# A change to a kernel

A Trainium2 kernel in raw Bass for eight cores. Each change is traced through the code before it is run; then its result is given, and at the end why.

## The inputs

The reference program's inputs, by name, type and shape, before any split over the cores:

~~~text
L0_attn_x: float32 [8, 2048, 1024]
L0_attn_Wq: float32 [1024, 1024]
L0_attn_Wk: float32 [1024, 256]
L0_attn_Wv: float32 [1024, 256]
L0_attn_Wo: float32 [1024, 1024]
L0_ffn_router_weight: float32 [16, 1024]
L0_ffn_e_bias: float32 [16]
L0_ffn_gate_w: float32 [16, 512, 1024]
L0_ffn_up_w: float32 [16, 512, 1024]
L0_ffn_down_w: float32 [16, 1024, 512]
L0_ffn_sh_gate_w: float32 [1024, 1024]
L0_ffn_sh_up_w: float32 [1024, 1024]
L0_ffn_sh_down_w: float32 [1024, 1024]
L1_attn_W_qkv: float32 [1024, 3072]
L1_attn_b_qkv: float32 [3072]
L1_attn_W_out: float32 [1024, 1024]
L1_attn_b_out: float32 [1024]
L1_ffn_w_gate: int32 [3072, 1024]
L1_ffn_w_up: int32 [3072, 1024]
L1_ffn_w_down: int32 [1024, 3072]
~~~

## The kernel

This version passes the check below. Parts that the changes do not touch are left out, as marked.

~~~python
import numpy as np
import ml_dtypes
import concourse.bass as bass
import concourse.mybir as mybir
from concourse.bass_utils import run_bass_kernel_spmd
F32 = mybir.dt.float32
F32R = mybir.dt.float32r
BF16 = mybir.dt.bfloat16
I32 = mybir.dt.int32
AF = mybir.ActivationFunctionType
ALU = mybir.AluOpType
AX = mybir.AxisListType
D = 1024
T = 2048
NCORE = 8
HD = 64
TC = 512
NTC = T // TC
NHC = D // 128
EPS = 1e-5
NE = 16
NXP = NE + 2
FF1 = 3072
NIC1 = FF1 // 128
DQ = 1.0 / 127.0
L0_PAIRS = [(0, 4), (1, 5), (2, 6), (3, 7), (8, 12), (9, 13), (10, 14), (11, 15)]
def build_program():
# ... lines 28 to 58 left out
    cmask = dt("cmask", [128, 4 * TC], BF16, kind="ExternalInput").ap()
# ... lines 60 to 62 left out
    A16 = 55296
    A32 = 5120
    C_ID, C_EB, C_BQK, C_BOUT, C_EPS = 0, 128, 144, 160, 168
    B_R2T, B_BR0, B_RWP = 0, 128, 256
    def sem(name):
        return nc.alloc_semaphore(name=name)
    def sems(name, n):
        return [nc.alloc_semaphore(name=f"{name}{i}") for i in range(n)]
# ... lines 71 to 89 left out
    c_tab, c_vw, c_bv = sems("c_tab", 2), sems("c_vw", 2), sem("c_bv")
    c_kw = [sems(f"c{l}_kw", 2) for l in range(2)]
    c_qw = [sems(f"c{l}_qw", 2) for l in range(2)]
# ... lines 93 to 95 left out
    c_ms, c_kmm, c_kev = sems("c_ms", 2), sems("c_kmm", 2), sems("c_kev", 2)
    c_krot, c_krope = sem("c_krot"), sem("c_krope")
    c_vmm, c_vev = sems("c_vmm", 2), sems("c_vev", 2)
    c_qmm, c_qev, c_qrot, c_qr = sems("c_qmm", 2), sem("c_qev"), sem("c_qrot"), sems("c_qr", 2)
    c_s, c_exp, c_msk, c_av = sems("c_s", 2), sems("c_exp", 2), sem("c_msk"), sems("c_av", 2)
    c_oev, c_rcp, c_bc, c_nrm = sems("c_oev", 2), sems("c_rcp", 2), sems("c_bc", 2), sems("c_nrm", 2)
    c_opj, c_fuse = sems("c_opj", 2), sems("c_fuse", 2)
    with (
        nc.sbuf_tensor("xn_sb", [128, NHC * T], BF16) as xn_sb,
        nc.sbuf_tensor("g_sb", [128, NHC * T], BF16) as g_sb,
        nc.sbuf_tensor("a16t", [128, A16], BF16) as a16t,
        nc.sbuf_tensor("a32t", [128, A32], F32) as a32t,
        nc.sbuf_tensor("cst32", [128, 192], F32) as cst32,
        nc.sbuf_tensor("cst16", [128, 1280], BF16) as cst16,
        nc.sbuf_tensor("axr", [128, 2048], F32R) as axr,
        nc.sbuf_tensor("cstr", [128, 128], F32R) as cstr,
        nc.sbuf_tensor("oneh_sb", [16, 16 * 128], BF16) as oneh_sb,
        nc.psum_tensor("pst0", [128, 1024], F32) as pst0,
        nc.psum_tensor("pst1", [128, 1024], F32) as pst1,
        nc.psum_tensor("pb4", [128, 512], F32) as pb4,
        nc.psum_tensor("pb5", [128, 512], F32) as pb5,
        nc.psum_tensor("pb6", [128, 512], F32) as pb6,
        nc.psum_tensor("pb7", [128, 512], F32) as pb7,
        nc.Block() as block,
    ):
        pst = [pst0, pst1]
        pb = [pst0[:, 0:512], pst0[:, 512:1024], pst1[:, 0:512], pst1[:, 512:1024],
              pb4[:, :], pb5[:, :], pb6[:, :], pb7[:, :]]
# ... lines 124 to 140 left out
        def xn(hc, t0, n):
            return xn_sb[:, hc * T + t0: hc * T + t0 + n]
        class Att:
            def __init__(self, L):
# ... lines 145 to 159 left out
                o += 16 * 65 * self.nvh
                self.qa, self.qb = [o, o + TC], [o + 2 * TC, o + 3 * TC]
                o += 4 * TC
# ... lines 163 to 165 left out
                self.pt = [o, o + 2 * TC]
                o += 6 * TC
# ... lines 168 to 173 left out
                self.cs = self.cm = o
                o += 2 * T if L == 0 else 4 * TC
                self.nrm = A16 - 1024
                assert o <= A16 if L else o <= A16
                self.sums, self.rcf, self.rt = 0, 2 * TC, 4 * TC
                self.xin = [6 * TC, 7 * TC]
                self.xout = [8 * TC, 9 * TC]
# ... lines 181 to 185 left out
            def vcol(self, kc, h):
                a = self.vtm + kc * 65 * self.nvh + h * 65
                return a16t[:, a:a + 65]
            def heads(self, p):
                if self.L == 0:
                    return p // 4, 2 * (p // 4), 2 * (p // 4) + 1
                return p, 2 * p, 2 * p + 1
            def masked(self, qc):
                return 32 * qc
        atts = [Att(0), Att(1)]
        def avb(qi):
            return (pb4, pb5) if qi % 2 == 0 else (pb6, pb7)
        def pbo(fc):
            return pb6 if fc % 2 == 0 else pb5
# ... lines 200 to 215 left out
        def ffn_done(e, L):
            e.wait_ge(e_gev if L == 0 else f_gev, 8 * NTC)
            e.wait_ge(e_dn if L == 0 else f_d, NXP * NTC if L == 0 else 32)
# ... lines 219 to 230 left out
        def gate_src(e, half):
            return (l0_g2[e, half], l0_u2[e, half]) if e < NE else (l0_sg2[e - NE, half], l0_su2[e - NE, half])
        def down_src(e):
            return l0_d2[e] if e < NE else l0_sd2[e - NE]
# ... lines 235 to 265 left out
        def g_wo(g, a, grp):
            if grp >= 2:
                g.wait_ge(c_opj[a.L], 8 * (grp - 1))
            fc = grp % 8
            g.dma_start(out=a16t[:, a.wob[fc % 2]:a.wob[fc % 2] + 1024],
                        in_=a.wo[fc]).then_inc(c_wo[a.L][fc % 2], 16)
        def g_att(g, a):
            L = a.L
# ... lines 274 to 277 left out
            else:
                g.dma_start(out=a16t[:, a.cm:a.cm + 4 * TC], in_=cmask[:, :]).then_inc(c_tab[L], 16)
# ... lines 280 to 286 left out
            for qi in range(32):
# ... lines 288 to 294 left out
                if qc >= 1:
                    if p == 0:
                        g_wo(g, a, (qc - 1) * 8)
                    if p < 7:
                        g_wo(g, a, (qc - 1) * 8 + p + 1)
            for fc in range(8):
                g_wo(g, a, 24 + fc)
        def g_end(g):
            g.wait_ge(s_cst, 160)
            for L in range(2):
                g.wait_ge(c_wo[L][0], 16 * 16)
                g.wait_ge(c_wo[L][1], 16 * 16)
        @block.gpsimd
        def _(g):
            g_consts(g)
            g_norm(g, 0)
            g_experts(g)
            g_att(g, atts[0])
            g_norm(g, 1)
            g_ffn(g)
            g_att(g, atts[1])
            g_end(g)
# ... lines 317 to 341 left out
        def q_att(q, a):
            L = a.L
# ... lines 344 to 357 left out
        def _(q):
            q_norm(q, 0)
            q_experts(q)
            q_att(q, atts[0])
            q_norm(q, 1)
            q_att(q, atts[1])
            q.wait_ge(c_st8[1][0], 16 * 16)
            q.wait_ge(c_st8[1][1], 16 * 16)
# ... lines 366 to 493 left out
        def t_kv(t, a):
            L = a.L
            for c in range(a.nkv):
                t.wait_ge(c_kw[L][c % 2], 16 * (c // 2 + 1))
                for tc in range(NTC):
                    n = c * NTC + tc
                    if n:
                        t.wait_ge(c_kev[L], n)
                    for hc in range(NHC):
                        i = t.matmul(pb6[:, :], a16t[:, a.wqb[c % 2] + hc * 128:a.wqb[c % 2] + (hc + 1) * 128],
                                     xn(hc, tc * TC, TC), start=(hc == 0), stop=(hc == NHC - 1))
                    i.then_inc(c_kmm[L], 1)
                    if L == 0:
                        t.wait_ge(c_kev[0], n + 1)
                        if n:
                            t.wait_ge(c_krope, n)
                        t.matmul(pb7[:, :], cst16[:, B_R2T:B_R2T + 128], a16t[:, a.qt:a.qt + TC],
                                 start=True, stop=True).then_inc(c_krot, 1)
            t.wait_ge(c_vw[L], 16)
            if L == 0:
                t.wait_ge(c_krope, a.nkv * NTC)
            for tt in range(16):
                for hf in range(a.nhalf):
                    n = tt * a.nhalf + hf
                    if n:
                        t.wait_ge(c_vev[L], n)
                    for hc in range(NHC):
                        w0 = a.sh + hc * a.vwid + hf * 512
                        i = t.matmul(pb7[0:128, 0:a.wvw], xn(hc, tt * 128, 128), a16t[:, w0:w0 + a.wvw],
                                     start=(hc == 0), stop=(hc == NHC - 1))
                    i.then_inc(c_vmm[L], 1)
        def t_out_mm(t, a, grp, p2, qi):
            fc, qcd = grp % 8, grp // 8
            L = a.L
            if p2 == 0:
                t.wait_ge(c_wo[L][fc % 2], 16 * (grp // 2 + 1))
                t.wait_ge(c_nrm[L], qi)
                if grp >= 2:
                    t.wait_ge(c_fuse[L], grp - 1)
            t.matmul(pbo(fc)[:, :], a16t[:, a.wob[fc % 2] + p2 * 128:a.wob[fc % 2] + p2 * 128 + 128],
                     a16t[:, a.oall[qcd % 2] + p2 * TC:a.oall[qcd % 2] + (p2 + 1) * TC],
                     start=(p2 == 0), stop=(p2 == 7)).then_inc(c_opj[L], 1)
        def t_bc(t, a, qi):
            L = a.L
            va, vb = avb(qi)
            t.wait_ge(c_rcp[L], qi + 1)
            t.wait_ge(c_oev[L], qi + 1)
            t.matmul(va[:, :], cst16[:, B_BR0:B_BR0 + 128], a16t[:, a.nrm:a.nrm + TC], start=True, stop=True)
            t.matmul(vb[:, :], cst16[:, B_BR0:B_BR0 + 128], a16t[:, a.nrm + TC:a.nrm + 2 * TC],
                     start=True, stop=True).then_inc(c_bc[L], 1)
        def t_av(t, a, qi, kc):
            L = a.L
            qc, p = qi // 8, qi % 8
            kch, kva, kvb = a.heads(p)
            va, vb = avb(qi)
            if kc == 0:
                if qi >= 2:
                    t.wait_ge(c_nrm[L], qi - 1)
                if qi >= 9:
                    t.wait_ge(c_fuse[L], qi - 8)
            if L == 1 and kc >= 4 * qc:
                t.wait_ge(c_msk, 4 * qi + kc - 4 * qc + 1)
            else:
                t.wait_ge(c_exp[L], a.base[qi] + kc + 1)
            last = kc == a.nkc[qc] - 1
            pt = a.pt[kc % 2]
            t.matmul(va[0:65, :], a.vcol(kc, kva), a16t[:, pt:pt + TC], start=(kc == 0), stop=last)
            t.matmul(vb[0:65, :], a.vcol(kc, kvb), a16t[:, pt + TC:pt + 2 * TC],
                     start=(kc == 0), stop=last).then_inc(c_av[L], 1)
        def t_att(t, a):
            L = a.L
            ffn_done(t, L)
            t.wait_ge(c_ms[L], 1)
            t_kv(t, a)
            t.wait_ge(c_kev[L], a.nkv * NTC)
            t.wait_ge(c_vev[L], 16 * a.nhalf)
            for qi in range(32):
                qc, p = qi // 8, qi % 8
                wp = p % 2
                kch, kva, kvb = a.heads(p)
                base, nkc = a.base[qi], a.nkc[qc]
                t.wait_ge(c_qw[L][wp], 16 * (qi // 2 + 1))
                if qi:
                    t.wait_ge(c_exp[L], base)
                for hc in range(NHC):
                    i = t.matmul(pst1[:, 0:512], a16t[:, a.wqb[wp] + hc * 128:a.wqb[wp] + (hc + 1) * 128],
                                 xn(hc, qc * TC, TC), start=(hc == 0), stop=(hc == NHC - 1))
                i.then_inc(c_qmm[L], 1)
                if L == 0:
                    t.wait_ge(c_qev, qi + 1)
                    t.matmul(pst1[:, 512:1024], cst16[:, B_R2T:B_R2T + 128], a16t[:, a.qt:a.qt + TC],
                             start=True, stop=True).then_inc(c_qrot, 1)
                t.wait_ge(c_qr[L], qi + 1)
                grp = qi - 8
                done = 0
                for kc in range(nkc):
                    if kc >= 2:
                        t.wait_ge(c_exp[L], base + kc - 1)
                    k0 = a.kfm + kch * T + kc * 128
                    t.matmul(pst[kc % 2][:, 0:512], a16t[:, k0:k0 + 128], a16t[:, a.qa[wp]:a.qa[wp] + TC],
                             start=True, stop=True)
                    t.matmul(pst[kc % 2][:, 512:1024], a16t[:, k0:k0 + 128], a16t[:, a.qb[wp]:a.qb[wp] + TC],
                             start=True, stop=True).then_inc(c_s[L], 1)
                    if kc == 1 and qi:
                        t_bc(t, a, qi - 1)
                    if kc >= 1:
                        t_av(t, a, qi, kc - 1)
                    if grp >= 0 and kc >= 4:
                        for _ in range(2 if kc >= nkc - 2 else 1):
                            if done < 8:
                                t_out_mm(t, a, grp, done, qi)
                                done += 1
                t_av(t, a, qi, nkc - 1)
                while grp >= 0 and done < 8:
                    t_out_mm(t, a, grp, done, qi)
                    done += 1
            t_bc(t, a, 31)
            for grp in range(24, 32):
                for p2 in range(8):
                    t_out_mm(t, a, grp, p2, 32)
        @block.tensor
        def _(t):
            t.wait_ge(s_cst, 160)
            t_norm(t, 0)
            t_experts(t)
            t_att(t, atts[0])
            t_norm(t, 1)
            t_ffn(t)
            t_att(t, atts[1])
# ... lines 623 to 670 left out
        def s_rcp(s, a, qi):
            L = a.L
            va, vb = avb(qi)
            s.wait_ge(c_av[L], a.base[qi + 1])
            if qi:
                s.wait_ge(c_bc[L], qi)
            s.activation(a32t[0:1, a.rcf:a.rcf + TC], va[64:65, :], AF.Ln)
            s.activation(a32t[0:1, a.rcf + TC:a.rcf + 2 * TC], vb[64:65, :], AF.Ln)
            s.drain()
            s.activation(a16t[0:1, a.nrm:a.nrm + 2 * TC], a32t[0:1, a.rcf:a.rcf + 2 * TC],
                         AF.Exp, scale=-1.0).then_inc(c_rcp[L], 1)
        def s_att(s, a):
            L = a.L
            s.wait_ge(c_ms[L], 1)
            for qi in range(32):
                qc = qi // 8
                if qi:
                    s_rcp(s, a, qi - 1)
                for kc in range(a.nkc[qc]):
                    i = a.base[qi] + kc
                    s.wait_ge(c_s[L], i + 1)
                    if kc >= 2:
                        s.wait_ge(c_av[L], i - 1)
                    elif qi:
                        s.wait_ge(c_av[L], a.base[qi])
                    pt = a.pt[kc % 2]
                    s.activation(a16t[:, pt:pt + 2 * TC], pst[kc % 2][:, 0:1024], AF.Exp,
                                 scale=0.125).then_inc(c_exp[L], 1)
            s_rcp(s, a, 31)
        @block.scalar
        def _(s):
            s.wait_ge(s_cst, 160)
            s_norm(s, 0)
            s_experts(s)
            s_att(s, atts[0])
            s_norm(s, 1)
            s_ffn(s)
            s_att(s, atts[1])
        def v_norm(v, L):
            if L == 1:
                v.wait_ge(c_opj[0], 256)
                v.wait_ge(c_bc[0], 32)
# ... lines 713 to 750 left out
        def v_router(v, tc):
            def at(o, n):
                return a32t[:, o:o + n]
# ... lines 754 to 761 left out
            S = at(o_scb, 64)
# ... lines 763 to 765 left out
            GS, MID, LH = at(o_rs + 64, 16), at(o_rs + 80, 16), at(o_rs + 96, 16)
# ... lines 767 to 773 left out
            PH, PL = at(o_rs + 80, 8), at(o_rs + 96, 8)
# ... lines 775 to 848 left out
        def v_rope(v, a, ps, t0, outs, signal):
            v.tensor_tensor(a32t[:, a.rt:a.rt + TC], ps, a16t[:, a.cs + T + t0:a.cs + T + t0 + TC], ALU.mult)
            v.tensor_tensor(a32t[:, a.rt + TC:a.rt + 2 * TC], a16t[:, a.qt:a.qt + TC],
                            a16t[:, a.cs + t0:a.cs + t0 + TC], ALU.mult)
            v.drain()
            for o, p0, p1 in outs:
                i = v.tensor_tensor(a16t[p0:p1, o:o + TC], a32t[p0:p1, a.rt:a.rt + TC],
                                    a32t[p0:p1, a.rt + TC:a.rt + 2 * TC], ALU.add)
            i.then_inc(signal, 1)
            v.drain()
        def v_kv(v, a):
            L = a.L
            v.wait_ge(c_tab[L], 16)
            for c in range(a.nkv):
                for tc in range(NTC):
                    n = c * NTC + tc
                    o = a.kfm + c * T + tc * TC
                    v.wait_ge(c_kmm[L], n + 1)
                    if L == 0:
                        if n:
                            v.wait_ge(c_krot, n)
                        v.tensor_copy(a16t[:, a.qt:a.qt + TC], pb6[:, :]).then_inc(c_kev[0], 1)
                        v.wait_ge(c_krot, n + 1)
                        v_rope(v, a, pb7[:, :], tc * TC, [(o, 0, 128)], c_krope)
                    else:
                        v.tensor_scalar(a16t[:, o:o + TC], pb6[:, :], cst32[:, C_BQK + 8 + c:C_BQK + 9 + c],
                                        None, ALU.add).then_inc(c_kev[1], 1)
            if L == 1:
                v.wait_ge(c_bv, 16)
            nh = a.wvw // HD
            for tt in range(16):
                for hf in range(a.nhalf):
                    v.wait_ge(c_vmm[L], tt * a.nhalf + hf + 1)
                    d0 = a.vtm + tt * 65 * a.nvh + hf * 8 * 65
                    dst = a16t[:, d0:d0 + nh * 65].rearrange("p (h w) -> p h w", w=65)[:, :, 0:64]
                    src = pb7[0:128, 0:a.wvw].rearrange("p (h w) -> p h w", w=64)
                    if L == 1:
                        v.tensor_tensor(dst, src, a16t[:, a.bvb + hf * 512:a.bvb + hf * 512 + a.wvw].rearrange(
                            "p (h w) -> p h w", w=64), ALU.add).then_inc(c_vev[1], 1)
                    else:
                        v.tensor_copy(dst, src).then_inc(c_vev[0], 1)
        def v_oev(v, a, qi):
            L = a.L
            qc, p = qi // 8, qi % 8
            va, vb = avb(qi)
            blk = a.oall[qc % 2] + p * TC
            v.wait_ge(c_av[L], a.base[qi + 1])
            if qc >= 2 and p == 0:
                v.wait_ge(c_opj[L], 64 * (qc - 1))
            v.tensor_copy(a16t[0:64, blk:blk + TC], va[0:64, :])
            v.tensor_copy(a16t[64:128, blk:blk + TC], vb[0:64, :]).then_inc(c_oev[L], 1)
        def v_nrm(v, a, qi):
            L = a.L
            qc, p = qi // 8, qi % 8
            va, vb = avb(qi)
            blk = a.oall[qc % 2] + p * TC
            v.wait_ge(c_bc[L], qi + 1)
            v.tensor_tensor(a16t[0:64, blk:blk + TC], a16t[0:64, blk:blk + TC], va[0:64, :], ALU.mult)
            v.tensor_tensor(a16t[64:128, blk:blk + TC], a16t[64:128, blk:blk + TC], vb[64:128, :],
                            ALU.mult).then_inc(c_nrm[L], 1)
        def v_fuse(v, a, grp):
            L = a.L
            fc, qcd = grp % 8, grp // 8
            xp = fc % 2
            xo = a32t[:, a.xout[xp]:a.xout[xp] + TC]
            v.wait_ge(c_opj[L], 8 * (grp + 1))
            v.wait_ge(c_xl[L][xp], 16 * (grp // 2 + 1))
            if grp >= 2:
                v.wait_ge(c_st8[L][xp], 16 * (grp // 2))
            v.scalar_tensor_tensor(xo, pbo(fc)[:, :],
                                   cst32[:, C_BOUT + fc:C_BOUT + fc + 1] if L == 1 else 0.0,
                                   g_sb[:, fc * T + qcd * TC:fc * T + qcd * TC + TC], ALU.add, ALU.mult)
            v.drain()
            v.tensor_tensor(xo, xo, a32t[:, a.xin[xp]:a.xin[xp] + TC], ALU.add).then_inc(c_fuse[L], 1)
        def v_att(v, a):
            L = a.L
            ffn_done(v, L)
            for tt in range(16):
                v.memset(a16t[:, a.vtm + tt * 65 * a.nvh:a.vtm + (tt + 1) * 65 * a.nvh].rearrange(
                    "p (h w) -> p h w", w=65)[:, :, 64:65], 1.0)
            for i in range(2):
                v.memset(a16t[64:128, a.qa[i]:a.qa[i] + TC], 0.0)
                v.memset(a16t[0:64, a.qb[i]:a.qb[i] + TC], 0.0)
            v.memset(a16t[:, a.nrm:a.nrm + 2 * TC], 0.0).then_inc(c_ms[L], 1)
            v_kv(v, a)
            for qi in range(32):
                qc, p = qi // 8, qi % 8
                wp = p % 2
                v.wait_ge(c_qmm[L], qi + 1)
                if L == 0:
                    v.tensor_copy(a16t[:, a.qt:a.qt + TC], pst1[:, 0:512]).then_inc(c_qev, 1)
                    v.wait_ge(c_qrot, qi + 1)
                    if qi >= 2:
                        v.wait_ge(c_s[L], a.base[qi - 1])
                    v_rope(v, a, pst1[:, 512:1024], qc * TC,
                           [(a.qa[wp], 0, 64), (a.qb[wp], 64, 128)], c_qr[0])
                else:
                    if qi >= 2:
                        v.wait_ge(c_s[L], a.base[qi - 1])
                    v.tensor_scalar(a16t[0:64, a.qa[wp]:a.qa[wp] + TC], pst1[0:64, 0:512],
                                    cst32[0:64, C_BQK + p:C_BQK + p + 1], None, ALU.add)
                    v.tensor_scalar(a16t[64:128, a.qb[wp]:a.qb[wp] + TC], pst1[64:128, 0:512],
                                    cst32[64:128, C_BQK + p:C_BQK + p + 1], None, ALU.add).then_inc(c_qr[1], 1)
                if qi:
                    v_oev(v, a, qi - 1)
                for kc in range(a.nkc[qc]):
                    if kc == 1 and qi:
                        v_nrm(v, a, qi - 1)
                    if L == 1 and kc >= 4 * qc:
                        j = kc - 4 * qc
                        cm = a16t[:, a.cm + j * TC:a.cm + (j + 1) * TC]
                        pt = a.pt[kc % 2]
                        v.wait_ge(c_exp[1], a.base[qi] + kc + 1)
                        v.tensor_tensor(a16t[:, pt:pt + TC], a16t[:, pt:pt + TC], cm, ALU.mult)
                        v.tensor_tensor(a16t[:, pt + TC:pt + 2 * TC], a16t[:, pt + TC:pt + 2 * TC], cm,
                                        ALU.mult).then_inc(c_msk, 1)
                if qi >= 8:
                    v_fuse(v, a, qi - 8)
            v_oev(v, a, 31)
            v_nrm(v, a, 31)
            for grp in range(24, 32):
                v_fuse(v, a, grp)
        @block.vector
        def _(v):
            v.wait_ge(s_cst, 160)
            v_norm(v, 0)
            v_experts(v)
            v_att(v, atts[0])
            v_norm(v, 1)
            v_ffn(v)
            v_att(v, atts[1])
    return nc
def _host_inputs(inputs):
# ... lines 982 to 1020 left out
    for hc in range(8):
# ... lines 1022 to 1063 left out
    cm = np.zeros((128, 4 * TC), f32)
    for j in range(4):
        kk = np.arange(128)[:, None] + 128 * j
        qq = np.arange(TC)[None, :]
        cm[:, j * TC:(j + 1) * TC] = (kk <= qq).astype(f32)
# ... lines 1069 to 1098 left out
    outs = [np.ascontiguousarray(np.asarray(r["out"]).T) for r in res.results]
    return np.stack(outs, axis=0).astype(np.float32)
~~~

## The check

Each version is built for the chip and then run in the instruction-level simulator with its race detector on. The run must end, and the outputs must be finite and agree with the reference within bounds. A version can fail by a data race, a semaphore race, a deadlock, NaN or inf, wrong values, a read of memory that it has not written, or a refusal by the build. The simulator fills memory that was never written with NaN and refuses most reads of bytes that still belong to an earlier tile. The race detector takes semaphore waits and drains, with what follows from them, as order. Queue order serves between TensorE's matmuls and transposes, except in the row-tile case below; on another engine it does not order a compute instruction's write after an earlier compute instruction's read, whatever the distance. It also counts as data races, when nothing orders them, two engines on one PSUM bank and 32-partition quadrant, reads included; two matmuls from different row tiles of one tiling mode into one bank and quadrant; and two Pool instructions in which different Q7 cores both read or both write the same 16 partitions, the cores being counted from each operand's start partition. A wait on an engine's compute instruction covers its earlier compute instructions. Most reads of SBUF or PSUM bytes last written under another tensor's name are refused, padding included.

## Change 1, to the kernel above

~~~diff
--- before.py
+++ after.py
@@ -56,7 +56,7 @@
     rwp_b = dt("rwp_b", [128, 1024], BF16, kind="ExternalInput").ap()
     r2t = dt("r2t", [128, 128], BF16, kind="ExternalInput").ap()
     cs2 = dt("cs2", [128, 2 * T], F32, kind="ExternalInput").ap()
-    cmask = dt("cmask", [128, 4 * TC], BF16, kind="ExternalInput").ap()
+    cmask = dt("cmask", [128, 256], BF16, kind="ExternalInput").ap()
     oneh = dt("oneh", [16, 16 * 128], BF16, kind="ExternalInput").ap()
     epsc = dt("epsc", [128, 1], F32, kind="ExternalInput").ap()
     br0 = dt("br0", [128, 128], BF16, kind="ExternalInput").ap()
@@ -97,8 +97,8 @@
     c_krot, c_krope = sem("c_krot"), sem("c_krope")
     c_vmm, c_vev = sems("c_vmm", 2), sems("c_vev", 2)
     c_qmm, c_qev, c_qrot, c_qr = sems("c_qmm", 2), sem("c_qev"), sem("c_qrot"), sems("c_qr", 2)
-    c_s, c_exp, c_msk, c_av = sems("c_s", 2), sems("c_exp", 2), sem("c_msk"), sems("c_av", 2)
-    c_oev, c_rcp, c_bc, c_nrm = sems("c_oev", 2), sems("c_rcp", 2), sems("c_bc", 2), sems("c_nrm", 2)
+    c_s, c_exp, c_av = sems("c_s", 2), sems("c_exp", 2), sems("c_av", 2)
+    c_ox, c_oy, c_nrm = sems("c_ox", 2), sems("c_oy", 2), sems("c_nrm", 2)
     c_opj, c_fuse = sems("c_opj", 2), sems("c_fuse", 2)
     with (
         nc.sbuf_tensor("xn_sb", [128, NHC * T], BF16) as xn_sb,
@@ -157,46 +157,51 @@
                 self.kfm = o
                 o += self.nkv * T
                 self.vtm = o
-                o += 16 * 65 * self.nvh
-                self.qa, self.qb = [o, o + TC], [o + 2 * TC, o + 3 * TC]
-                o += 4 * TC
+                o += 16 * self.vwid
+                self.q = [o, o + TC, o + 2 * TC]
+                o += 3 * TC
                 self.qt = o
                 self.bvb = o
                 o += TC if L == 0 else 1024
-                self.pt = [o, o + 2 * TC]
-                o += 6 * TC
+                self.pt = [o + 2 * TC * i for i in range(4)]
+                o += 8 * TC
                 self.sh = o
                 self.oall = [o, o + NHC * TC]
                 o += 2 * NHC * TC
                 self.wqb = [o, o + 1024]
                 self.wob = [o + 2048, o + 3072]
                 o += 4096
+                self.ones = o
+                o += 64
                 self.cs = self.cm = o
-                o += 2 * T if L == 0 else 4 * TC
-                self.nrm = A16 - 1024
-                assert o <= A16 if L else o <= A16
-                self.sums, self.rcf, self.rt = 0, 2 * TC, 4 * TC
-                self.xin = [6 * TC, 7 * TC]
-                self.xout = [8 * TC, 9 * TC]
+                o += 2 * T if L == 0 else 256
+                assert o <= A16
+                self.ysum, self.rcf, self.rt = 0, TC, 2 * TC
+                self.xin = [4 * TC, 5 * TC]
+                self.xout = [6 * TC, 7 * TC]
                 self.nkc = [16] * 4 if L == 0 else [4 * qc + 4 for qc in range(4)]
                 self.base = [0]
                 for qc in range(NTC):
                     for p in range(8):
                         self.base.append(self.base[-1] + self.nkc[qc])
-            def vcol(self, kc, h):
-                a = self.vtm + kc * 65 * self.nvh + h * 65
-                return a16t[:, a:a + 65]
+                self.tile = [(qi, kc) for qi in range(32) for kc in range(self.nkc[qi // 8])]
+            def first(self, qi, kc):
+                j = kc - 4 * (qi // 8)
+                return 128 * j if self.L and j > 0 else 0
+            def units(self, qi, kc):
+                n = self.nkc[qi // 8]
+                if self.L == 0:
+                    cutoff = [0, 0, 0, 0, 1, 2, 4, 6, 7, 8, 8, 10, 12, 13, 14, 15, 17]
+                    return cutoff[kc], cutoff[kc + 1]
+                if n == 4:
+                    return 2 * kc, 2 * kc + 2
+                u = [16 * k // n for k in (kc, kc + 1)]
+                return [x if x <= 8 else x + 1 for x in u]
             def heads(self, p):
                 if self.L == 0:
                     return p // 4, 2 * (p // 4), 2 * (p // 4) + 1
                 return p, 2 * p, 2 * p + 1
-            def masked(self, qc):
-                return 32 * qc
         atts = [Att(0), Att(1)]
-        def avb(qi):
-            return (pb4, pb5) if qi % 2 == 0 else (pb6, pb7)
-        def pbo(fc):
-            return pb6 if fc % 2 == 0 else pb5
         def g_consts(g):
             g.dma_start(out=cst32[:, C_ID:C_ID + 128], in_=ident[:, :]).then_inc(s_cst, 16)
             g.dma_start(out=cst32[:, C_EB:C_EB + 16], in_=l0_eb[:, :]).then_inc(s_cst, 16)
@@ -276,7 +281,7 @@
             if L == 0:
                 g.dma_start(out=a16t[:, a.cs:a.cs + 2 * T], in_=cs2[:, :]).then_inc(c_tab[L], 16)
             else:
-                g.dma_start(out=a16t[:, a.cm:a.cm + 4 * TC], in_=cmask[:, :]).then_inc(c_tab[L], 16)
+                g.dma_start(out=a16t[:, a.cm:a.cm + 256], in_=cmask[:, :]).then_inc(c_tab[L], 16)
                 g.dma_start(out=a16t[:, a.bvb:a.bvb + 1024], in_=l1_bvbc[:, :]).then_inc(c_bv, 16)
             for c in range(a.nkv):
                 if c >= 2:
@@ -292,13 +297,10 @@
                     g.wait_ge(c_qmm[L], qi - 1)
                 g.dma_start(out=a16t[:, a.wqb[p % 2]:a.wqb[p % 2] + 1024],
                             in_=a.wq[p]).then_inc(c_qw[L][p % 2], 16)
-                if qc >= 1:
-                    if p == 0:
-                        g_wo(g, a, (qc - 1) * 8)
-                    if p < 7:
-                        g_wo(g, a, (qc - 1) * 8 + p + 1)
-            for fc in range(8):
-                g_wo(g, a, 24 + fc)
+                if qi >= 9:
+                    g_wo(g, a, qi - 9)
+            for grp in range(23, 32):
+                g_wo(g, a, grp)
         def g_end(g):
             g.wait_ge(s_cst, 160)
             for L in range(2):
@@ -491,126 +493,155 @@
                                          a16t[:, f_ohp + ic * 1024 + tcc * TC:f_ohp + ic * 1024 + (tcc + 1) * TC],
                                          start=(ic == 0), stop=(ic == NIC1 - 1))
                         i.then_inc(f_d, 1)
+        def t_krot(t, a, n):
+            t.wait_ge(c_kev[0], n + 1)
+            if n >= 2:
+                t.wait_ge(c_krope, n - 1)
+            t.matmul(pb[4 + n % 2], cst16[:, B_R2T:B_R2T + 128], a16t[:, a.qt:a.qt + TC],
+                     start=True, stop=True).then_inc(c_krot, 1)
         def t_kv(t, a):
             L = a.L
             for c in range(a.nkv):
                 t.wait_ge(c_kw[L][c % 2], 16 * (c // 2 + 1))
                 for tc in range(NTC):
                     n = c * NTC + tc
-                    if n:
-                        t.wait_ge(c_kev[L], n)
+                    if n >= 4:
+                        t.wait_ge(c_kev[L], n - 3)
                     for hc in range(NHC):
-                        i = t.matmul(pb6[:, :], a16t[:, a.wqb[c % 2] + hc * 128:a.wqb[c % 2] + (hc + 1) * 128],
+                        i = t.matmul(pb[n % 4], a16t[:, a.wqb[c % 2] + hc * 128:a.wqb[c % 2] + (hc + 1) * 128],
                                      xn(hc, tc * TC, TC), start=(hc == 0), stop=(hc == NHC - 1))
                     i.then_inc(c_kmm[L], 1)
-                    if L == 0:
-                        t.wait_ge(c_kev[0], n + 1)
-                        if n:
-                            t.wait_ge(c_krope, n)
-                        t.matmul(pb7[:, :], cst16[:, B_R2T:B_R2T + 128], a16t[:, a.qt:a.qt + TC],
-                                 start=True, stop=True).then_inc(c_krot, 1)
+                    if L == 0 and n:
+                        t_krot(t, a, n - 1)
+            if L == 0:
+                t_krot(t, a, a.nkv * NTC - 1)
             t.wait_ge(c_vw[L], 16)
-            if L == 0:
-                t.wait_ge(c_krope, a.nkv * NTC)
+            t.wait_ge(c_kev[L], a.nkv * NTC)
             for tt in range(16):
                 for hf in range(a.nhalf):
                     n = tt * a.nhalf + hf
-                    if n:
-                        t.wait_ge(c_vev[L], n)
+                    if n >= 2:
+                        t.wait_ge(c_vev[L], n - 1)
                     for hc in range(NHC):
                         w0 = a.sh + hc * a.vwid + hf * 512
-                        i = t.matmul(pb7[0:128, 0:a.wvw], xn(hc, tt * 128, 128), a16t[:, w0:w0 + a.wvw],
+                        i = t.matmul(pb[6 + n % 2][:, 0:a.wvw], xn(hc, tt * 128, 128), a16t[:, w0:w0 + a.wvw],
                                      start=(hc == 0), stop=(hc == NHC - 1))
                     i.then_inc(c_vmm[L], 1)
-        def t_out_mm(t, a, grp, p2, qi):
+        def t_qmm(t, a, qi, hc):
+            L = a.L
+            wp = qi % 2
+            if hc == 0:
+                t.wait_ge(c_qw[L][wp], 16 * (qi // 2 + 1))
+                if qi:
+                    t.wait_ge(c_qev if L == 0 else c_qr[1], qi)
+                if L == 0 and qi >= 11:
+                    t.wait_ge(c_fuse[0], qi - 10)
+            i = t.matmul(pb6[:, :], a16t[:, a.wqb[wp] + hc * 128:a.wqb[wp] + (hc + 1) * 128],
+                         xn(hc, qi // 8 * TC, TC), start=(hc == 0), stop=(hc == NHC - 1))
+            if hc == NHC - 1:
+                i.then_inc(c_qmm[L], 1)
+        def t_qrot(t, a, qi):
+            t.wait_ge(c_qev, qi + 1)
+            if qi:
+                t.wait_ge(c_qr[0], qi)
+            t.matmul(pb7[:, :], cst16[:, B_R2T:B_R2T + 128], a16t[:, a.qt:a.qt + TC],
+                     start=True, stop=True).then_inc(c_qrot, 1)
+        def t_out_mm(t, a, grp, p2, bank):
             fc, qcd = grp % 8, grp // 8
             L = a.L
             if p2 == 0:
                 t.wait_ge(c_wo[L][fc % 2], 16 * (grp // 2 + 1))
-                t.wait_ge(c_nrm[L], qi)
-                if grp >= 2:
-                    t.wait_ge(c_fuse[L], grp - 1)
-            t.matmul(pbo(fc)[:, :], a16t[:, a.wob[fc % 2] + p2 * 128:a.wob[fc % 2] + p2 * 128 + 128],
+                t.wait_ge(c_nrm[L], 8 * (qcd + 1))
+            t.matmul(bank, a16t[:, a.wob[fc % 2] + p2 * 128:a.wob[fc % 2] + p2 * 128 + 128],
                      a16t[:, a.oall[qcd % 2] + p2 * TC:a.oall[qcd % 2] + (p2 + 1) * TC],
                      start=(p2 == 0), stop=(p2 == 7)).then_inc(c_opj[L], 1)
-        def t_bc(t, a, qi):
-            L = a.L
-            va, vb = avb(qi)
-            t.wait_ge(c_rcp[L], qi + 1)
-            t.wait_ge(c_oev[L], qi + 1)
-            t.matmul(va[:, :], cst16[:, B_BR0:B_BR0 + 128], a16t[:, a.nrm:a.nrm + TC], start=True, stop=True)
-            t.matmul(vb[:, :], cst16[:, B_BR0:B_BR0 + 128], a16t[:, a.nrm + TC:a.nrm + 2 * TC],
-                     start=True, stop=True).then_inc(c_bc[L], 1)
-        def t_av(t, a, qi, kc):
-            L = a.L
-            qc, p = qi // 8, qi % 8
-            kch, kva, kvb = a.heads(p)
-            va, vb = avb(qi)
+        def t_unit(t, a, qi, u):
+            if u < 8:
+                if qi + 2 < 32:
+                    t_qmm(t, a, qi + 2, u)
+            elif u == 8:
+                if qi + 2 < 32:
+                    t_qrot(t, a, qi + 2)
+            elif qi >= 8:
+                if u == 9 and a.L == 0 and qi + 2 < 32:
+                    t.wait_ge(c_qev, qi + 3)
+                if u == 9 and qi >= 9:
+                    t.wait_ge(c_fuse[a.L], qi - 8)
+                t_out_mm(t, a, qi - 8, u - 9, pb[6 + a.L])
+        def t_scores(t, a, i):
+            L = a.L
+            qi, kc = a.tile[i]
             if kc == 0:
-                if qi >= 2:
-                    t.wait_ge(c_nrm[L], qi - 1)
-                if qi >= 9:
-                    t.wait_ge(c_fuse[L], qi - 8)
-            if L == 1 and kc >= 4 * qc:
-                t.wait_ge(c_msk, 4 * qi + kc - 4 * qc + 1)
-            else:
-                t.wait_ge(c_exp[L], a.base[qi] + kc + 1)
-            last = kc == a.nkc[qc] - 1
-            pt = a.pt[kc % 2]
-            t.matmul(va[0:65, :], a.vcol(kc, kva), a16t[:, pt:pt + TC], start=(kc == 0), stop=last)
-            t.matmul(vb[0:65, :], a.vcol(kc, kvb), a16t[:, pt + TC:pt + 2 * TC],
-                     start=(kc == 0), stop=last).then_inc(c_av[L], 1)
+                t.wait_ge(c_qr[L], qi + 1)
+            k0 = a.kfm + a.heads(qi % 8)[0] * T + kc * 128
+            f = a.first(qi, kc)
+            q0 = a.q[qi % 3]
+            diag = L == 1 and kc >= 4 * (qi // 8)
+            ps = pst[i % 2]
+            t.matmul(ps[:, f:512], a16t[0:64, k0:k0 + 128], a16t[0:64, q0 + f:q0 + TC],
+                     start=True, stop=not diag)
+            m = t.matmul(ps[:, 512 + f:1024], a16t[64:128, k0:k0 + 128], a16t[64:128, q0 + f:q0 + TC],
+                         start=True, stop=not diag)
+            if diag:
+                idn = a16t[:, a.cm + 128:a.cm + 256]
+                t.matmul(ps[:, f:f + 128], idn, a16t[:, a.cm:a.cm + 128], start=False, stop=True)
+                m = t.matmul(ps[:, 512 + f:512 + f + 128], idn, a16t[:, a.cm:a.cm + 128],
+                             start=False, stop=True)
+            m.then_inc(c_s[L], 1)
+        def t_av(t, a, i):
+            L = a.L
+            qi, kc = a.tile[i]
+            n = a.nkc[qi // 8]
+            f = a.first(qi, kc)
+            st, sp = kc == 0, kc == n - 1
+            pt = a.pt[i % 4]
+            pa, pc = a16t[:, pt + f:pt + TC], a16t[:, pt + TC + f:pt + 2 * TC]
+            v0 = a.vtm + kc * a.vwid + a.heads(qi % 8)[1] * HD
+            one = a16t[:, a.ones:a.ones + 64]
+            t.wait_ge(c_exp[L], i + 1)
+            if kc == 0 and qi:
+                t.wait_ge(c_ox[L], qi)
+            t.matmul(pb4[0:64, f:TC], a16t[:, v0:v0 + 64], pa, start=st, stop=sp)
+            t.matmul(pb4[64:128, f:TC], a16t[:, v0 + 64:v0 + 128], pc, start=st, stop=sp)
+            if kc == 0 and qi:
+                t.wait_ge(c_oy[L], qi)
+            t.matmul(pb5[0:64, f:TC], one, pa, start=st, stop=sp)
+            t.matmul(pb5[64:128, f:TC], one, pc, start=st, stop=sp).then_inc(c_av[L], 1)
         def t_att(t, a):
             L = a.L
             ffn_done(t, L)
             t.wait_ge(c_ms[L], 1)
             t_kv(t, a)
-            t.wait_ge(c_kev[L], a.nkv * NTC)
+            t.wait_ge(c_tab[L], 16)
             t.wait_ge(c_vev[L], 16 * a.nhalf)
-            for qi in range(32):
-                qc, p = qi // 8, qi % 8
-                wp = p % 2
-                kch, kva, kvb = a.heads(p)
-                base, nkc = a.base[qi], a.nkc[qc]
-                t.wait_ge(c_qw[L][wp], 16 * (qi // 2 + 1))
-                if qi:
-                    t.wait_ge(c_exp[L], base)
+            if L == 0:
+                t.wait_ge(c_krope, a.nkv * NTC)
+            for qi in range(2):
                 for hc in range(NHC):
-                    i = t.matmul(pst1[:, 0:512], a16t[:, a.wqb[wp] + hc * 128:a.wqb[wp] + (hc + 1) * 128],
-                                 xn(hc, qc * TC, TC), start=(hc == 0), stop=(hc == NHC - 1))
-                i.then_inc(c_qmm[L], 1)
+                    t_qmm(t, a, qi, hc)
                 if L == 0:
-                    t.wait_ge(c_qev, qi + 1)
-                    t.matmul(pst1[:, 512:1024], cst16[:, B_R2T:B_R2T + 128], a16t[:, a.qt:a.qt + TC],
-                             start=True, stop=True).then_inc(c_qrot, 1)
-                t.wait_ge(c_qr[L], qi + 1)
-                grp = qi - 8
-                done = 0
-                for kc in range(nkc):
-                    if kc >= 2:
-                        t.wait_ge(c_exp[L], base + kc - 1)
-                    k0 = a.kfm + kch * T + kc * 128
-                    t.matmul(pst[kc % 2][:, 0:512], a16t[:, k0:k0 + 128], a16t[:, a.qa[wp]:a.qa[wp] + TC],
-                             start=True, stop=True)
-                    t.matmul(pst[kc % 2][:, 512:1024], a16t[:, k0:k0 + 128], a16t[:, a.qb[wp]:a.qb[wp] + TC],
-                             start=True, stop=True).then_inc(c_s[L], 1)
-                    if kc == 1 and qi:
-                        t_bc(t, a, qi - 1)
-                    if kc >= 1:
-                        t_av(t, a, qi, kc - 1)
-                    if grp >= 0 and kc >= 4:
-                        for _ in range(2 if kc >= nkc - 2 else 1):
-                            if done < 8:
-                                t_out_mm(t, a, grp, done, qi)
-                                done += 1
-                t_av(t, a, qi, nkc - 1)
-                while grp >= 0 and done < 8:
-                    t_out_mm(t, a, grp, done, qi)
-                    done += 1
-            t_bc(t, a, 31)
+                    t_qrot(t, a, qi)
+            t_scores(t, a, 0)
+            t_scores(t, a, 1)
+            ntile = len(a.tile)
+            for i in range(ntile):
+                qi, kc = a.tile[i]
+                if i + 2 < ntile:
+                    t.wait_ge(c_exp[L], i + 1)
+                    t_scores(t, a, i + 2)
+                u0, u1 = a.units(qi, kc)
+                for u in range(u0, u1):
+                    t_unit(t, a, qi, u)
+                if i:
+                    t_av(t, a, i - 1)
+            t_av(t, a, ntile - 1)
             for grp in range(24, 32):
+                if grp >= 26:
+                    t.wait_ge(c_fuse[L], grp - 1)
+                elif grp == 24:
+                    t.wait_ge(c_fuse[L], 24)
                 for p2 in range(8):
-                    t_out_mm(t, a, grp, p2, 32)
+                    t_out_mm(t, a, grp, p2, pb[6 + grp % 2])
         @block.tensor
         def _(t):
             t.wait_ge(s_cst, 160)
@@ -668,35 +699,19 @@
                         s.wait_ge(f_d, (sc * NHC + hcc) * 2 + tcc + 1)
                         s.activation(g_sb[:, c0:c0 + TC], pb[4 + tcc], AF.Silu,
                                      scale=DQ * DQ).then_inc(f_gev, 1)
-        def s_rcp(s, a, qi):
-            L = a.L
-            va, vb = avb(qi)
-            s.wait_ge(c_av[L], a.base[qi + 1])
-            if qi:
-                s.wait_ge(c_bc[L], qi)
-            s.activation(a32t[0:1, a.rcf:a.rcf + TC], va[64:65, :], AF.Ln)
-            s.activation(a32t[0:1, a.rcf + TC:a.rcf + 2 * TC], vb[64:65, :], AF.Ln)
-            s.drain()
-            s.activation(a16t[0:1, a.nrm:a.nrm + 2 * TC], a32t[0:1, a.rcf:a.rcf + 2 * TC],
-                         AF.Exp, scale=-1.0).then_inc(c_rcp[L], 1)
         def s_att(s, a):
             L = a.L
             s.wait_ge(c_ms[L], 1)
-            for qi in range(32):
-                qc = qi // 8
-                if qi:
-                    s_rcp(s, a, qi - 1)
-                for kc in range(a.nkc[qc]):
-                    i = a.base[qi] + kc
-                    s.wait_ge(c_s[L], i + 1)
-                    if kc >= 2:
-                        s.wait_ge(c_av[L], i - 1)
-                    elif qi:
-                        s.wait_ge(c_av[L], a.base[qi])
-                    pt = a.pt[kc % 2]
-                    s.activation(a16t[:, pt:pt + 2 * TC], pst[kc % 2][:, 0:1024], AF.Exp,
-                                 scale=0.125).then_inc(c_exp[L], 1)
-            s_rcp(s, a, 31)
+            for i in range(len(a.tile)):
+                qi, kc = a.tile[i]
+                f = a.first(qi, kc)
+                s.wait_ge(c_s[L], i + 1)
+                if i >= 4:
+                    s.wait_ge(c_av[L], i - 3)
+                pt = a.pt[i % 4]
+                s.activation(a16t[:, pt:pt + 2 * TC].rearrange("p (h w) -> p h w", w=TC)[:, :, f:TC],
+                             pst[i % 2][:, 0:1024].rearrange("p (h w) -> p h w", w=TC)[:, :, f:TC], AF.Exp,
+                             scale=0.125).then_inc(c_exp[L], 1)
         @block.scalar
         def _(s):
             s.wait_ge(s_cst, 160)
@@ -709,7 +724,6 @@
         def v_norm(v, L):
             if L == 1:
                 v.wait_ge(c_opj[0], 256)
-                v.wait_ge(c_bc[0], 32)
                 v.wait_ge(c_st8[0][0], 256)
                 v.wait_ge(c_st8[0][1], 256)
             v.memset(a16t[:, o_bcs:o_bcs + 1024], 0.0)
@@ -846,15 +860,13 @@
                         h0 = f_ohp + ic * 1024 + tcc * TC
                         v.tensor_tensor(a16t[:, h0:h0 + TC], a32t[:, f_osilu[tcc]:f_osilu[tcc] + TC],
                                         pb[2 + tcc], ALU.mult).then_inc(f_h, 1)
-        def v_rope(v, a, ps, t0, outs, signal):
+        def v_rope(v, a, ps, t0, o, signal):
             v.tensor_tensor(a32t[:, a.rt:a.rt + TC], ps, a16t[:, a.cs + T + t0:a.cs + T + t0 + TC], ALU.mult)
             v.tensor_tensor(a32t[:, a.rt + TC:a.rt + 2 * TC], a16t[:, a.qt:a.qt + TC],
                             a16t[:, a.cs + t0:a.cs + t0 + TC], ALU.mult)
             v.drain()
-            for o, p0, p1 in outs:
-                i = v.tensor_tensor(a16t[p0:p1, o:o + TC], a32t[p0:p1, a.rt:a.rt + TC],
-                                    a32t[p0:p1, a.rt + TC:a.rt + 2 * TC], ALU.add)
-            i.then_inc(signal, 1)
+            v.tensor_tensor(a16t[:, o:o + TC], a32t[:, a.rt:a.rt + TC],
+                            a32t[:, a.rt + TC:a.rt + 2 * TC], ALU.add).then_inc(signal, 1)
             v.drain()
         def v_kv(v, a):
             L = a.L
@@ -867,55 +879,71 @@
                     if L == 0:
                         if n:
                             v.wait_ge(c_krot, n)
-                        v.tensor_copy(a16t[:, a.qt:a.qt + TC], pb6[:, :]).then_inc(c_kev[0], 1)
+                        v.tensor_copy(a16t[:, a.qt:a.qt + TC], pb[n % 4]).then_inc(c_kev[0], 1)
                         v.wait_ge(c_krot, n + 1)
-                        v_rope(v, a, pb7[:, :], tc * TC, [(o, 0, 128)], c_krope)
+                        v_rope(v, a, pb[4 + n % 2], tc * TC, o, c_krope)
                     else:
-                        v.tensor_scalar(a16t[:, o:o + TC], pb6[:, :], cst32[:, C_BQK + 8 + c:C_BQK + 9 + c],
+                        v.tensor_scalar(a16t[:, o:o + TC], pb[n % 4], cst32[:, C_BQK + 8 + c:C_BQK + 9 + c],
                                         None, ALU.add).then_inc(c_kev[1], 1)
             if L == 1:
                 v.wait_ge(c_bv, 16)
-            nh = a.wvw // HD
             for tt in range(16):
                 for hf in range(a.nhalf):
-                    v.wait_ge(c_vmm[L], tt * a.nhalf + hf + 1)
-                    d0 = a.vtm + tt * 65 * a.nvh + hf * 8 * 65
-                    dst = a16t[:, d0:d0 + nh * 65].rearrange("p (h w) -> p h w", w=65)[:, :, 0:64]
-                    src = pb7[0:128, 0:a.wvw].rearrange("p (h w) -> p h w", w=64)
+                    n = tt * a.nhalf + hf
+                    v.wait_ge(c_vmm[L], n + 1)
+                    d0 = a.vtm + tt * a.vwid + hf * 512
+                    src = pb[6 + n % 2][:, 0:a.wvw]
                     if L == 1:
-                        v.tensor_tensor(dst, src, a16t[:, a.bvb + hf * 512:a.bvb + hf * 512 + a.wvw].rearrange(
-                            "p (h w) -> p h w", w=64), ALU.add).then_inc(c_vev[1], 1)
+                        v.tensor_tensor(a16t[:, d0:d0 + a.wvw], src,
+                                        a16t[:, a.bvb + hf * 512:a.bvb + hf * 512 + a.wvw],
+                                        ALU.add).then_inc(c_vev[1], 1)
                     else:
-                        v.tensor_copy(dst, src).then_inc(c_vev[0], 1)
+                        v.tensor_copy(a16t[:, d0:d0 + a.wvw], src).then_inc(c_vev[0], 1)
+        def v_q(v, a, qi):
+            L = a.L
+            qc, p = qi // 8, qi % 8
+            q0 = a.q[qi % 3]
+            v.wait_ge(c_qmm[L], qi + 1)
+            if qi >= 3:
+                v.wait_ge(c_s[L], a.base[qi - 2])
+            if L == 0:
+                if qi:
+                    v.wait_ge(c_qrot, qi)
+                v.tensor_copy(a16t[:, a.qt:a.qt + TC], pb6[:, :]).then_inc(c_qev, 1)
+                v.wait_ge(c_qrot, qi + 1)
+                v_rope(v, a, pb7[:, :], qc * TC, q0, c_qr[0])
+            else:
+                v.tensor_scalar(a16t[:, q0:q0 + TC], pb6[:, :], cst32[:, C_BQK + p:C_BQK + p + 1],
+                                None, ALU.add).then_inc(c_qr[1], 1)
         def v_oev(v, a, qi):
             L = a.L
             qc, p = qi // 8, qi % 8
-            va, vb = avb(qi)
             blk = a.oall[qc % 2] + p * TC
             v.wait_ge(c_av[L], a.base[qi + 1])
             if qc >= 2 and p == 0:
                 v.wait_ge(c_opj[L], 64 * (qc - 1))
-            v.tensor_copy(a16t[0:64, blk:blk + TC], va[0:64, :])
-            v.tensor_copy(a16t[64:128, blk:blk + TC], vb[0:64, :]).then_inc(c_oev[L], 1)
+            v.tensor_copy(a16t[:, blk:blk + TC], pb4[:, :]).then_inc(c_ox[L], 1)
+            v.tensor_copy(a32t[:, a.ysum:a.ysum + TC], pb5[:, :]).then_inc(c_oy[L], 1)
         def v_nrm(v, a, qi):
             L = a.L
-            qc, p = qi // 8, qi % 8
-            va, vb = avb(qi)
-            blk = a.oall[qc % 2] + p * TC
-            v.wait_ge(c_bc[L], qi + 1)
-            v.tensor_tensor(a16t[0:64, blk:blk + TC], a16t[0:64, blk:blk + TC], va[0:64, :], ALU.mult)
-            v.tensor_tensor(a16t[64:128, blk:blk + TC], a16t[64:128, blk:blk + TC], vb[64:128, :],
+            blk = a.oall[qi // 8 % 2] + qi % 8 * TC
+            v.drain()
+            v.reciprocal(a32t[:, a.rcf:a.rcf + TC], a32t[:, a.ysum:a.ysum + TC])
+            v.drain()
+            v.tensor_tensor(a16t[:, blk:blk + TC], a16t[:, blk:blk + TC], a32t[:, a.rcf:a.rcf + TC],
                             ALU.mult).then_inc(c_nrm[L], 1)
+            v.drain()
         def v_fuse(v, a, grp):
             L = a.L
             fc, qcd = grp % 8, grp // 8
             xp = fc % 2
             xo = a32t[:, a.xout[xp]:a.xout[xp] + TC]
+            bank = pb[6 + L] if grp < 24 else pb[6 + grp % 2]
             v.wait_ge(c_opj[L], 8 * (grp + 1))
             v.wait_ge(c_xl[L][xp], 16 * (grp // 2 + 1))
             if grp >= 2:
                 v.wait_ge(c_st8[L][xp], 16 * (grp // 2))
-            v.scalar_tensor_tensor(xo, pbo(fc)[:, :],
+            v.scalar_tensor_tensor(xo, bank,
                                    cst32[:, C_BOUT + fc:C_BOUT + fc + 1] if L == 1 else 0.0,
                                    g_sb[:, fc * T + qcd * TC:fc * T + qcd * TC + TC], ALU.add, ALU.mult)
             v.drain()
@@ -923,48 +951,21 @@
         def v_att(v, a):
             L = a.L
             ffn_done(v, L)
-            for tt in range(16):
-                v.memset(a16t[:, a.vtm + tt * 65 * a.nvh:a.vtm + (tt + 1) * 65 * a.nvh].rearrange(
-                    "p (h w) -> p h w", w=65)[:, :, 64:65], 1.0)
-            for i in range(2):
-                v.memset(a16t[64:128, a.qa[i]:a.qa[i] + TC], 0.0)
-                v.memset(a16t[0:64, a.qb[i]:a.qb[i] + TC], 0.0)
-            v.memset(a16t[:, a.nrm:a.nrm + 2 * TC], 0.0).then_inc(c_ms[L], 1)
+            v.memset(a16t[:, a.ones:a.ones + 64], 1.0).then_inc(c_ms[L], 1)
             v_kv(v, a)
+            v_q(v, a, 0)
+            v_q(v, a, 1)
             for qi in range(32):
-                qc, p = qi // 8, qi % 8
-                wp = p % 2
-                v.wait_ge(c_qmm[L], qi + 1)
-                if L == 0:
-                    v.tensor_copy(a16t[:, a.qt:a.qt + TC], pst1[:, 0:512]).then_inc(c_qev, 1)
-                    v.wait_ge(c_qrot, qi + 1)
-                    if qi >= 2:
-                        v.wait_ge(c_s[L], a.base[qi - 1])
-                    v_rope(v, a, pst1[:, 512:1024], qc * TC,
-                           [(a.qa[wp], 0, 64), (a.qb[wp], 64, 128)], c_qr[0])
-                else:
-                    if qi >= 2:
-                        v.wait_ge(c_s[L], a.base[qi - 1])
-                    v.tensor_scalar(a16t[0:64, a.qa[wp]:a.qa[wp] + TC], pst1[0:64, 0:512],
-                                    cst32[0:64, C_BQK + p:C_BQK + p + 1], None, ALU.add)
-                    v.tensor_scalar(a16t[64:128, a.qb[wp]:a.qb[wp] + TC], pst1[64:128, 0:512],
-                                    cst32[64:128, C_BQK + p:C_BQK + p + 1], None, ALU.add).then_inc(c_qr[1], 1)
                 if qi:
                     v_oev(v, a, qi - 1)
-                for kc in range(a.nkc[qc]):
-                    if kc == 1 and qi:
-                        v_nrm(v, a, qi - 1)
-                    if L == 1 and kc >= 4 * qc:
-                        j = kc - 4 * qc
-                        cm = a16t[:, a.cm + j * TC:a.cm + (j + 1) * TC]
-                        pt = a.pt[kc % 2]
-                        v.wait_ge(c_exp[1], a.base[qi] + kc + 1)
-                        v.tensor_tensor(a16t[:, pt:pt + TC], a16t[:, pt:pt + TC], cm, ALU.mult)
-                        v.tensor_tensor(a16t[:, pt + TC:pt + 2 * TC], a16t[:, pt + TC:pt + 2 * TC], cm,
-                                        ALU.mult).then_inc(c_msk, 1)
-                if qi >= 8:
-                    v_fuse(v, a, qi - 8)
+                if qi >= 9:
+                    v_fuse(v, a, qi - 9)
+                if qi:
+                    v_nrm(v, a, qi - 1)
+                if qi + 2 < 32:
+                    v_q(v, a, qi + 2)
             v_oev(v, a, 31)
+            v_fuse(v, a, 23)
             v_nrm(v, a, 31)
             for grp in range(24, 32):
                 v_fuse(v, a, grp)
@@ -1061,11 +1062,8 @@
     for s in range(2):
         cs[s * 64:(s + 1) * 64, :T] = cos_t.T
         cs[s * 64:(s + 1) * 64, T:] = sin_t.T
-    cm = np.zeros((128, 4 * TC), f32)
-    for j in range(4):
-        kk = np.arange(128)[:, None] + 128 * j
-        qq = np.arange(TC)[None, :]
-        cm[:, j * TC:(j + 1) * TC] = (kk <= qq).astype(f32)
+    kk, qq = np.arange(128)[:, None], np.arange(128)[None, :]
+    cm = np.concatenate([np.where(kk > qq, f32(-30000.0), f32(0.0)), np.eye(128, dtype=f32)], axis=1)
     shared = dict(
         l0_wq2=wq2, l0_wk2=wk2, l0_wv2=wv2, l0_wo2=wo2, l0_eb=ebc,
         l0_g2=g2, l0_u2=u2, l0_d2=d2, l0_sg2=sg2, l0_su2=su2, l0_sd2=sd2,
~~~

### Trace

1. Hunks in the diff's order.
- `cmask` becomes [128, 256]. `c_msk`, `c_oev`, `c_rcp`, `c_bc` go; `c_ox`, `c_oy` arrive.
- `Att`: unpadded V, three q slots, four `pt` slots, a 64-column `ones`, new a32t offsets, `tile`, `first`, `units`. `vcol`, `masked`, `avb`, `pbo` go.
- `g_att`: 256-column mask load; `g_wo` of group qi-9 per qi, then 23 to 31.
- `t_kv`: K in banks 0-3, rotation in 4/5, V in 6/7.
- `t_qmm`, `t_qrot`, `t_out_mm`, `t_unit`: banks 6 and 7, `c_qev`, `c_qr`, `c_qrot`, `c_fuse`, `c_opj`.
- `t_scores`, `t_av`: banks 0-3, 4, 5; `c_s`, `c_exp`, `c_av`.
- `s_att`: one exp per tile; `s_rcp` goes. `v_norm` loses its `c_bc` wait.
- Vector: `v_rope`, `v_kv`, `v_q`, `v_oev`, `v_nrm`, `v_fuse`, `v_att`. Host: mask plus identity.

2. Space. From kfm in layer 1: K 16384, V 16384, q 1536, bvb 1024, pt 4096, sh 8192, weights 4096, ones 64, cm 256, in all 52032 of 55296 columns. The start of `o` is left out, but the old total (53504 plus that start) passed the same assert and the new one is smaller. In a32t xout ends at 8*512 = 4096, below 5120.

3. K projection, layer 0. Trip n=4 reuses pb[0] after `t.wait_ge(c_kev[L], n - 3)`, so copy 0 is done. `t_krot` n=2 reuses pb4 after `c_krope` >= 1. Can `qt` be overwritten while a rotation reads it? Vector waits `c_krot` >= n before the copy, and its own rope reads are followed by `v.drain()`. Before the first use of banks 4 and 5 by AV, `t_att` waits for all `c_krope`. V: n=2 reuses pb6 after `c_vev` >= 1. These hold.

4. Scores and mask. Head a uses partitions 0-63 into bank 0 or 2, head b partitions 64-127 into bank 1 or 3, so the two 64-row tiles never share a bank. The diagonal additions use all 128 rows, a different tiling mode, with `start=False` on columns whose written bits the previous matmul set; the Trainium skill on PSUM says such a matmul adds there and that the stop flag has no effect. Tile i+2 waits `c_exp` >= i+1, which frees pst[i%2]. At kc=1, qc=0, f=128: scores, exp and AV all touch columns 128 to 511 only, so no unwritten column is read.

5. AV and normalisation. `pt[i % 4]` is rewritten after `c_av` >= i-3, so tile i-4 is consumed. The first AV of a new qi waits `c_ox` >= qi for bank 4 and `c_oy` >= qi for bank 5. kc=0 always has f=0, so its start matmul covers all 512 columns in both partition halves. `v_nrm` drains before the reciprocal, before the multiply, and after it; that covers `ysum`, `rcf` and the in-place block. The rewrite of `oall` at qi=16 waits `c_opj` >= 64, meaning groups 0 to 7.

6. Deadlock question: does a unit wait for a fuse that stands behind an AV not yet issued? In layer 0, `cutoff` gives no unit before kc=3, while the last AV of qi-1 is issued at kc=0. At qi=9 `t_qmm(11)` waits `c_fuse` >= 1; vector reaches `v_fuse(0)` after `v_oev(8)`, whose AVs are issued by then. In layer 1 units at kc=0 wait only `c_qr[1]` >= qi+2, posted one vector iteration earlier. The `g_wo` of group 0, issued at g's qi=9 after `c_qmm` >= 8, is available well before tensor step 8 needs it. No cycle appears.

7. Layer 0 bank 6: projection and output share it. Output at step qi waits `c_qev` >= qi+3, so the projection copy is done. The projection for step qi+1 waits `c_fuse` >= qi-7, so that output is fused. At qi=29 the wait is 32, the final count. Bank 7 serves rotation only until the tail: group 24 waits fuse 24, group 26 waits 25, and so on. This closes.

8. Layer 1 bank 7: output goes to `pb[6 + a.L]`, which is pb7, and `v_fuse` reads `pb[6 + L]`. Does anything else write pb7 in layer 1? Step 1 lists `t_qrot`, called by `elif u == 8:` under only `if qi + 2 < 32:`, with no test of the layer. Does unit 8 occur in layer 1? With n=4 the ranges end at 8, so units 0 to 7 only. With n=8, kc=4: `u = [16 * k // n for k in (kc, kc + 1)]` gives [8, 10], and `x if x <= 8 else x + 1` gives [8, 11]. `range(8, 11)` is 8, 9, 10. With n=12, kc=6 gives [8, 10]; with n=16, kc=8 gives [8, 10]. Unit 8 therefore runs for every qi from 8 to 29 in layer 1.

9. What that rotation does there. `t.wait_ge(c_qev, qi + 1)` is called with qi+2; `c_qev` is a single semaphore left at 32 by layer 0, so the largest wait, 32, passes. `c_qr[0]` is also 32. The matmul reads `a.qt`, which is the written `bvb` region in layer 1, and writes all of pb7 with start=True. Nobody waits `c_qrot` in layer 1, so no hang follows.

10. Ordering at qi=9. Group 0 was written to pb7 at step 8. `v_fuse(0)` reads pb7 in vector iteration 9, after `v_oev(8)`. Tensor at qi=9, kc=4 issues the stray `t_qrot(11)` at unit 8, before unit 9's `t.wait_ge(c_fuse[a.L], qi - 8)`. Tensor's earlier waits could cover the fuse some other way: `c_ox`, `c_oy` >= 9 come from `v_oev(8)`, before the fuse; `c_qr[1]` >= 11 comes from vector iteration 8; `c_exp` comes through scores and AV; `c_qw` comes through `c_qmm`; `c_nrm` is waited only in `t_out_mm`, and at 8. None follows `v_fuse(0)`. A VectorE read and a TensorE write of one bank and all quadrants are unordered, and the write may also destroy group 0's sum. At qi=8 there was no earlier output, so qi=9 is the first instance; it repeats through qi=29.

11. Remaining places. The dropped `c_bc` wait in `v_norm` is covered on the tensor side by `c_opj` >= 256. The tail in layer 1 puts group 24 in pb6 and group 25 in pb7 after fuse 24. `t_norm`, `q_att` and the gating in `g_att` are left out and not judged. The host mask, -30000 times 0.125 inside exp, gives zero weight.

12. Weighing: the layer 0 path is ordered in what is printed. The one fault is layer 1's unit 8, whose pb7 write has no wait against `v_fuse`. It lacks an ordering edge on every schedule, and the race detector looks for exactly such an edge. Wrong values are a possible consequence, behind the race. The forecast is a data race on PSUM bank 7.

Verdict before the run: it fails with a data race (chance of passing: 5 in 100).

### Result

The version failed with a data race.

~~~text
PsumBankConflict: PSUM bank conflict (core 0): PE WRITE(pb7) and the earlier DVE READ(pb7) both use PSUM bank 7, partitions 0-31, and nothing orders them: the earlier instruction is DVE instruction #1502 and engine PE is only synchronized with DVE instructions through #1501.
Prior Instruction I-29458 : DVE TensorScalarPtr out=[dt.float32@a32t_set+3072:[[5120, 128], [1, 512]]] in=[dt.float32@pb7_set:[[512, 128], [1, 512]], dt.float32@cst32_set+160:[[192, 128], [1, 1]], dt.bfloat16@g_sb_set:[[16384, 128], [1, 512]]] op0=AluOpType.add reverse0=False op1=AluOpType.mult reverse1=False apply_transpose=False is_tensor_scalar_addr=False is_scalar_tensor_tensor=True is_tensor_tensor_scan=False negate_second_output=False 
Current Instruction I-18789 :  PE Matmult out=[dt.float32@pb7_set:[[512, 128], [1, 512]]] in=[dt.bfloat16@a16t_set+34304:[[55296, 128], [1, 512]], dt.bfloat16@cst16_set:[[1280, 128], [1, 128]]] start_tensor_calc=True stop_tensor_calc=True tile_size=(128, 128) tile_position=(0, 0)  update:S[c_qrot]++1
~~~

## Trying a fix

Step 10 found it: PE is the stray layer 1 `t_qrot(11)`, given away by `c_qrot` and `a16t`+34304, which is `qt`; DVE #1502 is `v_fuse(0)`, PE being ordered only through #1501. Unit 8 needs a layer test, since layer 1 has nothing to rotate; an added `c_fuse` wait would keep a useless write.

~~~diff
--- before.py
+++ after.py
@@ -561,5 +561,5 @@
                     t_qmm(t, a, qi + 2, u)
             elif u == 8:
-                if qi + 2 < 32:
+                if a.L == 0 and qi + 2 < 32:
                     t_qrot(t, a, qi + 2)
             elif qi >= 8:
~~~

With the test, layer 1 writes pb7 in the attention loop only for output groups, each behind the `c_fuse` wait at unit 9. No wait in layer 1 counts `c_qrot`, so no count is missed, and layer 0 is unchanged. The remaining risk is a second fault later in layer 1, in its tail or in the values, which the stop at group 0 could have hidden. The printed waits there close, so a pass is likely. Chance of passing: 91 in 100.

The patched version passed the check.

The pass confirms that layer 1 works without the rotation; it was not run on a chip. The patch cures the fault: layer 1 never used the rotated result, so nothing of the change is given up and no order is added. The forecast's "each behind the `c_fuse` wait at unit 9" is false for group 0: the wait stands under `qi >= 9`, and group 0 is written at qi=8. It needs no such wait: bank 7's last reader before it is the V copy, which `t.wait_ge(c_vev[L], 16 * a.nhalf)` covers.

## Why change 1 failed

The case is decided by the checker's rule on two engines in one PSUM bank and quadrant, reads included. Before the change, the query rotation stood under `if L == 0:` and wrote `pst1[:, 512:1024]`, so layer 1 had none. A chip could be harmed too: the Trainium skill on PSUM says that two engines in one bank and quadrant at the same time raise an error and spoil reads, and a rotation that ran before the read would overwrite group 0's sum.

The trace in hindsight. The forecast was right. Steps 8 to 10 decided it and hold, and the patched version's pass bears them out.

Two side claims are false. Step 6 says that layer 1 units at kc=0 "wait only `c_qr[1]` >= qi+2", but `t_qmm` at hc 0 also waits for `c_qw[L][wp]`. Step 7 says "Bank 7 serves rotation only until the tail", but the V projection also writes `pb[6 + n % 2]`, bank 7 on odd n.

Step 2's unseen start of `o` is settled by the offset printed in the message: 34304 = 16384 + 16384 + 1536, so K starts at 0. Step 11 left `t_norm` and others unjudged, as stated; the patched version shows no fault there under the check.

To carry over. When a change shares one work schedule between two layers and gives a bank a different role in each, check for each unit whether its work belongs to the layer, and whether its waits order its write after the bank's last reader in that layer. A wait that the earlier layer has already satisfied adds no order against the later layer's instructions.
